# A change to a kernel

A Trainium2 kernel in Tile for eight cores. Each change is traced through the code before it is run; then its result is given, and at the end why.

## The inputs

From the reference program:

~~~python
kernel_name = 'mk_seq_postln_d1_jaxref_r8_8279a6'
~~~

The reference program's inputs, by name, type and shape, before any split over the cores:

~~~text
L0_attn_hidden_states: bfloat16 [8, 512, 256]
L0_attn_Wq: bfloat16 [256, 256]
L0_attn_Wk: bfloat16 [256, 256]
L0_attn_Wv: bfloat16 [256, 256]
L0_attn_Wo: bfloat16 [256, 256]
L0_attn_Wg1: bfloat16 [8, 256]
L0_attn_Wg2: bfloat16 [256, 8]
L0_attn_o_norm_weight: bfloat16 [8]
L0_ffn_shared_w1: bfloat16 [2, 256, 176]
L0_ffn_shared_b1: bfloat16 [2, 176]
L0_ffn_shared_w2: bfloat16 [2, 176, 256]
L0_ffn_shared_b2: bfloat16 [2, 256]
L0_ffn_routed_w1: bfloat16 [16, 256, 176]
L0_ffn_routed_b1: bfloat16 [16, 176]
L0_ffn_routed_w2: bfloat16 [16, 176, 256]
L0_ffn_routed_b2: bfloat16 [16, 256]
L0_ffn_centroids: bfloat16 [16, 256]
L0_ffn_bias: bfloat16 [16]
~~~

## The kernel

This version passes the check below. Lines that stand in the diff are not repeated here, as marked.

~~~python
import numpy as np
import concourse.bass as bass
import concourse.tile as tile
from concourse import mybir
F32 = mybir.dt.float32
BF = mybir.dt.bfloat16
ALU = mybir.AluOpType
ACTF = mybir.ActivationFunctionType
AX = mybir.AxisListType
PSUM = bass.MemoryType.PSUM
P = 128
NT = 4
H = 32
BIG = 1.0e30
SCALE = float(1.0 / np.sqrt(8.0))
def input_shard_spec():
    return {"L0_attn_hidden_states": (("core_a", "core_b", "hbm"), None, None)}
def _const_table():
    p = np.arange(P)
    cols = {}
    parts = []
    at = 0
    def add(name, a):
        nonlocal at
        a = np.asarray(a, np.float32).reshape(P, -1)
        cols[name] = (at, at + a.shape[1])
        at += a.shape[1]
        parts.append(a)
    inv = 1.0 / 10000.0 ** (np.arange(0, 8, 2, dtype=np.float32) / 8.0)
    rot = np.zeros((P, NT, 16), np.float32)
    for j in range(NT):
        ang = (j * P + p).astype(np.float32)[:, None] * inv[None, :].astype(np.float32)
        rot[:, j, 0:4] = rot[:, j, 4:8] = np.cos(ang)
# ... lines 34 to 40 stand in the diff
    for j in range(NT):
        for n in range(16):
            kc[:, j, n] = np.where(4 * j + p // 32 == n, -BIG, 0.0)
        kc[:, j, 16] = 1.0
    add("kc", kc)
    q = np.arange(P)
    add("qsel", np.where((p[:, None] < 4) & (q[None, :] // 32 == p[:, None]), 1.0, 0.0))
    gm = np.zeros((P, NT, 16), np.float32)
    for j in range(NT):
        for r in range(4):
            gm[r, j, 4 * j + r + 1:] = -BIG
            gm[r, j, 4 * j + r] = BIG
    add("gm", gm)
    add("exp8", np.where((p[:, None] < 16) & (q[None, :] // 8 == p[:, None]), 0.125, 0.0))
    add("ones2", np.where(p[:, None] < 2, 1.0, 0.0) * np.ones((1, P)))
    return np.concatenate(parts, 1), cols
def bc(ap, shape):
    return ap.to_broadcast(shape)
def kernel(tc, ins, outs):
    nc = tc.nc
    pe, dve, act, pool = nc.tensor, nc.vector, nc.scalar, nc.gpsimd
    def full(h):
        return h[tuple(slice(None) for _ in h.shape)]
    A = lambda n: full(ins["L0_attn_" + n])
    M = lambda n: full(ins["L0_ffn_" + n])
    x_d = A("hidden_states")
    out_d = outs[0]
    table, cols = _const_table()
    table_d = nc.inline_tensor(table)
# ... lines 70 to 93 stand in the diff
        with nc.allow_non_contiguous_dma(reason="352 biases"):
# ... lines 95 to 220 stand in the diff
            t2 = wp.tile([P, 64, 2, 4], F32, name="rt2")
            b4 = bq[:].rearrange("p (h d) -> p h d", d=8)
            b5 = bq[:].rearrange("p (h t d) -> p h t d", t=2, d=4)
# ... lines 224 to 260 stand in the diff
                          skip_group_check=True)
# ... lines 262 to 352 stand in the diff
            act.activation(e[:], b[:], ACTF.Exp, scale=-1.0)
            dve.tensor_scalar(e[:], e[:], 1.0, None, ALU.add)
            sc = wp.tile([P, 16], F32, name="sc")
            dve.reciprocal(sc[:], e[:])
# ... lines 357 to 362 stand in the diff
            dve.tensor_reduce(dn[:], gt[:], axis=AX.X, op=ALU.add)
            dve.tensor_scalar(dn[:], dn[:], 1e-8, None, ALU.max)
# ... lines 365 to 407 stand in the diff
                (recv,) = cc.sems
# ... lines 409 to 436 stand in the diff
~~~

## The check

Each version is built for the chip and then run in the instruction-level simulator with its race detector on. The run must end, and the outputs must be finite and agree with the reference within bounds. A version can fail by a data race, a semaphore race, a deadlock, NaN or inf, wrong values, a read of memory that it has not written, or a refusal by the build. The simulator fills memory that was never written with NaN and refuses most reads of bytes that still belong to an earlier tile. Tile gives a tile its slot at its first write; tiles of one tag take their slots in the order in which the code first writes them, while other ready work may be reordered; a deadlock over slots is found when the kernel is built.

## Change 1, to the kernel above

~~~diff
--- before.py
+++ after.py
@@ -34,7 +34,6 @@
         rot[:, j, 8:12] = -np.sin(ang)
         rot[:, j, 12:16] = np.sin(ang)
     add("rot", rot)
-    add("ident", np.eye(P))
     add("avg", (p[:, None] // 32 == np.arange(4)[None, :]) / 32.0)
     add("hmask", (p[:, None] // 8 == np.arange(16)[None, :]))
     kc = np.zeros((P, NT, 24), np.float32)
@@ -70,24 +69,32 @@
     with tc.sbuf_pool(name="const", bufs=1) as cp, \
             tc.sbuf_pool(name="work", bufs=2) as wp, \
             tc.tile_pool(name="ps", bufs=1, space=PSUM) as pp:
+        act.preload_act_table_set("natural_log_exp_and_others")
         xin = cp.tile([P, NT, 256], BF, name="xin")
-        nc.sync.dma_start(out=xin[:], in_=x_d[0].rearrange("(j p) d -> p j d", p=P))
+        xv = x_d[0].rearrange("(j p) d -> p j d", p=P)
+        wraw = cp.tile([P, 4, 2, 256], BF, name="wraw")
         cst = cp.tile([P, table.shape[1]], F32, name="cst")
-        nc.scalar.dma_start(out=cst[:], in_=table_d[:, :])
-        wraw = cp.tile([P, 4, 2, 256], BF, name="wraw")
-        for n, w in enumerate(("Wq", "Wk", "Wv", "Wo")):
-            (nc.sync if n % 2 else nc.scalar).dma_start(
-                out=wraw[:, n], in_=A(w).rearrange("(t p) i -> p t i", p=P))
+        rot_w = cols["rot"][1]
+        def load_w(q, n, w):
+            q.dma_start(out=wraw[:, n], in_=A(w).rearrange("(t p) i -> p t i", p=P))
+        nc.sync.dma_start(out=xin[:, 0], in_=xv[:, 0])
+        load_w(nc.scalar, 0, "Wq")
+        load_w(nc.sync, 1, "Wk")
+        nc.scalar.dma_start(out=cst[:, :rot_w], in_=table_d[:, :rot_w])
+        load_w(nc.sync, 2, "Wv")
         wg1 = cp.tile([8, 256], BF, name="wg1")
-        nc.sync.dma_start(out=wg1[:], in_=A("Wg1")[:, :])
+        nc.scalar.dma_start(out=wg1[:], in_=A("Wg1")[:, :])
         wg2 = cp.tile([P, 2, 8], BF, name="wg2")
         nc.sync.dma_start(out=wg2[:], in_=A("Wg2").rearrange("(t p) r -> p t r", p=P))
+        nc.scalar.dma_start(out=cst[:, rot_w:], in_=table_d[:, rot_w:])
+        nc.sync.dma_start(out=xin[:, 1:], in_=xv[:, 1:])
+        load_w(nc.sync, 3, "Wo")
         onw8 = cp.tile([P, 8], BF, name="onw8")
-        nc.scalar.dma_start(out=onw8[:], in_=A("o_norm_weight")[None, :].to_broadcast([P, 8]))
+        nc.sync.dma_start(out=onw8[:], in_=A("o_norm_weight")[None, :].to_broadcast([P, 8]))
         rbias = cp.tile([P, 16], BF, name="rbias")
-        nc.scalar.dma_start(out=rbias[:], in_=M("bias")[None, :].to_broadcast([P, 16]))
+        nc.sync.dma_start(out=rbias[:], in_=M("bias")[None, :].to_broadcast([P, 16]))
         cen = cp.tile([16, 256], BF, name="cen")
-        nc.scalar.dma_start(out=cen[:], in_=M("centroids")[:, :])
+        nc.sync.dma_start(out=cen[:], in_=M("centroids")[:, :])
         b1r = cp.tile([P, 22], BF, name="b1r")
         nc.sync.dma_start(out=b1r[:], in_=M("routed_b1").flatten().rearrange("(p j) -> p j", p=P))
         sb1r = cp.tile([88, 4], BF, name="sb1r")
@@ -95,126 +102,150 @@
             nc.sync.dma_start(out=sb1r[:], in_=M("shared_b1").flatten().rearrange("(q p) -> p q", p=88))
         rb2 = cp.tile([P, 256], BF, name="rb2")
         sb2 = cp.tile([P, 256], BF, name="sb2")
-        pool.memset(rb2[:], 0.0)
-        pool.memset(sb2[:], 0.0)
+        dve.memset(rb2[:], 0.0)
+        dve.memset(sb2[:], 0.0)
         nc.sync.dma_start(out=rb2[0:16, :], in_=M("routed_b2")[:, :])
         nc.sync.dma_start(out=sb2[0:2, :], in_=M("shared_b2")[:, :])
         w1 = cp.tile([P, 2, 16, 176], BF, name="w1")
         w2 = cp.tile([P, 22, 256], BF, name="w2")
         w1s = cp.tile([P, 2, 2, 176], BF, name="w1s")
         w2s = cp.tile([88, 4, 256], BF, name="w2s")
-        nc.sync.dma_start(out=w1s[:], in_=M("shared_w1").rearrange("n (p t) f -> p n t f", t=2))
-        nc.sync.dma_start(out=w2s[:], in_=M("shared_w2").rearrange("n (q p) d -> p (n q) d", p=88))
-        for e in range(0, 16, 4):
-            for t in range(2):
-                nc.sync.dma_start(out=w1[:, t, e:e + 4],
-                                  in_=M("routed_w1")[e:e + 4].rearrange("e (p t) f -> p t e f", t=2)[:, t])
         w2v = M("routed_w2").rearrange("e f d -> (e f) d").rearrange("(p j) d -> p j d", p=P)
         nc.sync.dma_start(out=w2[:, 0:11], in_=w2v[:, 0:11])
         nc.sync.dma_start(out=w2[:, 11:22], in_=w2v[:, 11:22])
+        for e in range(0, 16, 4):
+            for t in range(2):
+                nc.sync.dma_start(out=w1[:, t, e:e + 4],
+                                  in_=M("routed_w1")[e:e + 4].rearrange("e (p t) f -> p t e f", t=2)[:, t])
+        nc.sync.dma_start(out=w1s[:], in_=M("shared_w1").rearrange("n (p t) f -> p n t f", t=2))
+        nc.sync.dma_start(out=w2s[:], in_=M("shared_w2").rearrange("n (q p) d -> p (n q) d", p=88))
         def C(name):
             a, b = cols[name]
             return cst[:, a:b]
-        ident = C("ident")
         rot = C("rot").rearrange("p (j c) -> p j c", j=NT)
         avg = C("avg")
         hmask = C("hmask")
+        kcv = C("kc").rearrange("p (j c) -> p j c", j=NT)
         identb = cp.tile([P, P], BF, name="identb")
-        dve.tensor_copy(identb[:], ident)
+        ident = cp.tile([P, P], F32, name="ident")
         gmb = cp.tile([P, NT, 16], BF, name="gmb")
-        pool.tensor_copy(gmb[:], C("gm").rearrange("p (j n) -> p j n", j=NT))
         qselb = cp.tile([P, P], BF, name="qselb")
-        pool.tensor_copy(qselb[:], C("qsel"))
         exp8b = cp.tile([P, P], BF, name="exp8b")
-        pool.tensor_copy(exp8b[:], C("exp8"))
         ones2b = cp.tile([P, P], BF, name="ones2b")
-        pool.tensor_copy(ones2b[:], C("ones2"))
         qaug = [cp.tile([P, H, 32], BF, name=f"qaug{j}") for j in range(NT)]
         kaug = [cp.tile([P, H, 32], BF, name=f"kaug{j}") for j in range(NT)]
         qaT = [cp.tile([P, 8, P], BF, name=f"qaT{j}") for j in range(NT)]
         kaT = [cp.tile([P, 8, P], BF, name=f"kaT{j}") for j in range(NT)]
         vaug = [cp.tile([P, H, 9], BF, name=f"vaug{j}") for j in range(NT)]
-        kcv = C("kc").rearrange("p (j c) -> p j c", j=NT)
-        for j in range(NT):
-            pool.tensor_copy(kaug[j][:, :, 8:32], bc(kcv[:, j][:, None, :], [P, H, 24]))
-            pool.memset(qaug[j][:, :, 8:32], 0.0)
-            pool.memset(vaug[j][:, :, 8:9], 1.0)
-        def ps_bank(dt=F32, shape=(P, 512), tag="mm", bufs=2):
-            return pp.tile(list(shape), dt, name="t_" + tag, tag=tag, bufs=bufs)
-        xT = cp.tile([P, 2, NT * P], BF, name="xT")
-        for t in range(2):
-            b = ps_bank(BF, (P, NT * P))
-            for j in range(NT):
-                pe.transpose(b[:, j * P:(j + 1) * P], xin[:, j, t * P:(t + 1) * P], identb[:])
-            act.copy(xT[:, t], b[:])
+        xT = cp.tile([P, 2, NT, P], BF, name="xT")
         wT = cp.tile([P, 2, 4, 256], BF, name="wT")
-        for n in range(3):
-            b = ps_bank(BF, (P, 2, 256))
-            for t in range(2):
-                for o in range(2):
-                    pe.transpose(b[:, t, o * P:(o + 1) * P], wraw[:, n, o, t * P:(t + 1) * P], identb[:])
-            dve.tensor_copy(wT[:, :, n], b[:])
-        wg2T = cp.tile([8, 256], BF, name="wg2T")
-        b = ps_bank(BF, (P, 2, P))
-        for t in range(2):
-            pe.transpose(b[:8, t], wg2[:, t], identb[:])
-        act.copy(wg2T[:], b[:8].rearrange("p t q -> p (t q)"))
-        b = ps_bank(F32, (P, 2, 256))
-        for t in range(2):
-            pe.matmul(b[:, t], wg1[:, t * P:(t + 1) * P], wg2T[:], start=True, stop=True)
-        act.copy(wT[:, :, 3], b[:])
         woT = cp.tile([P, 2, 256], BF, name="woT")
-        def late_setup():
-            onwc = cp.tile([P, 8], F32, name="onwc")
-            dve.tensor_copy(onwc[:], onw8[:])
-            b = ps_bank(BF, (P, 2, 256))
-            onb = cp.tile([P, 2, 256], BF, name="onb")
-            dve.tensor_tensor(onb[:].rearrange("p o (h d) -> p (o h) d", d=8),
-                              wraw[:, 3].rearrange("p o (h d) -> p (o h) d", d=8),
-                              bc(onwc[:, None, :], [P, 64, 8]), ALU.mult)
-            for t in range(2):
-                for o in range(2):
-                    pe.transpose(b[:, t, o * P:(o + 1) * P], onb[:, o, t * P:(t + 1) * P], identb[:])
-            dve.tensor_copy(woT[:], b[:])
         cenT = cp.tile([P, 2, 16], F32, name="cenT")
-        b1f = cp.tile([P, 22], F32, name="b1f")
         nb1 = cp.tile([P, 22], F32, name="nb1")
         sb1 = cp.tile([88, 4], F32, name="sb1")
         rbf = cp.tile([P, 16], F32, name="rbf")
         c8 = cp.tile([P, 256], BF, name="c8")
         diag = cp.tile([P, 22, P], BF, name="diag")
+        kmT = cp.tile([P, 2, 16], F32, name="kmT")
+        eps = cp.tile([P, 1], F32, name="eps")
+        fin = cp.tile([P, NT, 256], BF, name="fin")
+        allout = cp.tile([P, NT, 8, 256], BF, name="allout")
+        qk = [None] * NT
+        lsg = [None] * NT
+        x1 = [None] * NT
+        x1T = [None] * NT
+        G = [None] * NT
+        opsum = [None] * NT
+        def bank(dt=F32, shape=(P, 512), tag="mm", bufs=2):
+            return pp.tile(list(shape), dt, name="t_" + tag, tag=tag, bufs=bufs)
+        def copy(eng, out, in_):
+            (act.copy if eng is act else eng.tensor_copy)(out, in_)
+        def consts():
+            dve.memset(ident[:], 1.0)
+            pool.affine_select(out=ident[:], in_=ident[:], pattern=[[1, P]], compare_op=ALU.is_equal,
+                               fill=0.0, base=0, channel_multiplier=-1)
+            pool.tensor_copy(identb[:], ident[:])
+            dve.memset(kmT[:], 0.0)
+            dve.memset(eps[:], 1e-5)
+            dve.memset(qaug[0][:, :, 8:32], 0.0)
+            dve.memset(vaug[0][:, :, 8:9], 1.0)
+        def fill(j):
+            pool.tensor_copy(kaug[j][:, :, 8:32], bc(kcv[:, j][:, None, :], [P, H, 24]))
+            if j:
+                pool.memset(qaug[j][:, :, 8:32], 0.0)
+                pool.memset(vaug[j][:, :, 8:9], 1.0)
+        def consts2():
+            pool.tensor_copy(gmb[:], C("gm").rearrange("p (j n) -> p j n", j=NT))
+            pool.tensor_copy(qselb[:], C("qsel"))
+            pool.tensor_copy(exp8b[:], C("exp8"))
+            pool.tensor_copy(ones2b[:], C("ones2"))
+        def x_transposed(j, eng):
+            b = bank(BF, (P, 2, P))
+            for t in range(2):
+                pe.transpose(b[:, t], xin[:, j, t * P:(t + 1) * P], identb[:])
+            copy(eng, xT[:, :, j], b[:])
+        def w_transposed(n, eng):
+            b = bank(BF, (P, 2, 256))
+            for t in range(2):
+                for o in range(2):
+                    pe.transpose(b[:, t, o * P:(o + 1) * P], wraw[:, n, o, t * P:(t + 1) * P], identb[:])
+            copy(eng, wT[:, :, n], b[:])
+        def wg_transposed():
+            wg2T = cp.tile([8, 256], BF, name="wg2T")
+            b = bank(BF, (P, 2, P))
+            for t in range(2):
+                pe.transpose(b[:8, t], wg2[:, t], identb[:])
+            act.copy(wg2T[:], b[:8].rearrange("p t q -> p (t q)"))
+            yield
+            b = bank(F32, (P, 2, 256))
+            for t in range(2):
+                pe.matmul(b[:, t], wg1[:, t * P:(t + 1) * P], wg2T[:], start=True, stop=True)
+            act.copy(wT[:, :, 3], b[:])
+            yield
+        def wo_setup():
+            onb = cp.tile([P, 2, 256], BF, name="onb")
+            pool.tensor_tensor(onb[:].rearrange("p o (h d) -> p (o h) d", d=8),
+                               wraw[:, 3].rearrange("p o (h d) -> p (o h) d", d=8),
+                               bc(onw8[:, None, :], [P, 64, 8]), ALU.mult)
+            yield
+            yield
+            b = bank(BF, (P, 2, 256))
+            for t in range(2):
+                for o in range(2):
+                    pe.transpose(b[:, t, o * P:(o + 1) * P], onb[:, o, t * P:(t + 1) * P], identb[:])
+            dve.tensor_copy(woT[:], b[:])
+            yield
         def moe_setup():
             cenf = cp.tile([16, 256], F32, name="cenf")
-            dve.tensor_copy(cenf[:], cen[:])
-            b = ps_bank(F32, (P, 2, 16))
+            pool.tensor_copy(cenf[:], cen[:])
+            pool.tensor_scalar(nb1[:], b1r[:], -1.0, None, ALU.mult)
+            pool.tensor_copy(sb1[:], sb1r[:])
+            pool.tensor_copy(rbf[:], rbias[:])
+            yield
+            b = bank(F32, (P, 2, 16))
             for t in range(2):
                 pe.transpose(b[:, t], cenf[:, t::2], ident[:16, :16])
             dve.tensor_copy(cenT[:], b[:])
-            dve.tensor_copy(b1f[:], b1r[:])
-            dve.tensor_scalar(nb1[:], b1r[:], -1.0, None, ALU.mult)
-            dve.tensor_copy(sb1[:], sb1r[:])
-            dve.tensor_copy(rbf[:], rbias[:])
+            yield
+        def bias_setup():
             for k in range(0, 22, 2):
                 pool.tensor_tensor(diag[:, k:k + 2], bc(identb[:, None, :], [P, 2, P]),
                                    bc(b1r[:, k:k + 2, None], [P, 2, P]), ALU.mult)
-            b = ps_bank(F32, (P, 256))
+                if k % 4 == 2:
+                    yield
+        def bias_setup2():
+            b = pp.tile([P, 256], F32, name="yacc", tag="y", bufs=1)
             pe.matmul(b[:], exp8b[:], rb2[:], start=True, stop=False)
             for k in range(22):
                 pe.matmul(b[:], diag[:, k], w2[:, k], start=False, stop=(k == 21))
+                if k % 4 == 3:
+                    yield
             dve.tensor_copy(c8[:], b[:])
-        kmT = cp.tile([P, 2, 16], F32, name="kmT")
-        dve.memset(kmT[:], 0.0)
-        qk = [None] * NT
-        sg = [None] * NT
-        def proj(j):
-            bq = ps_bank(F32, (P, 512))
-            bv = ps_bank(F32, (P, 512))
-            for t in range(2):
-                lhs = xT[:, t, j * P:(j + 1) * P]
-                pe.matmul(bq[:], lhs, wT[:, t, 0:2], start=(t == 0), stop=(t == 1))
-            for t in range(2):
-                lhs = xT[:, t, j * P:(j + 1) * P]
-                pe.matmul(bv[:], lhs, wT[:, t, 2:4], start=(t == 0), stop=(t == 1))
+            yield
+        def proj(j, evac):
+            bq = bank()
+            for t in range(2):
+                pe.matmul(bq[:], xT[:, t, j], wT[:, t, 0:2], start=(t == 0), stop=(t == 1))
             f = wp.tile([P, 64, 8], F32, name="qkf", bufs=NT)
             qk[j] = f
             t1 = wp.tile([P, 64, 8], F32, name="rt1")
@@ -224,37 +255,50 @@
             dve.tensor_tensor(t1[:], b4, bc(rot[:, j, None, 0:8], [P, 64, 8]), ALU.mult)
             dve.tensor_tensor(t2[:, :, 0], b5[:, :, 1], bc(rot[:, j, None, 8:12], [P, 64, 4]), ALU.mult)
             dve.tensor_tensor(t2[:, :, 1], b5[:, :, 0], bc(rot[:, j, None, 12:16], [P, 64, 4]), ALU.mult)
-            dve.tensor_tensor(f[:], t1[:], t2[:].rearrange("p h t d -> p h (t d)"), ALU.add)
-            pool.tensor_copy(kaug[j][:, :, 0:8], f[:, 32:64])
-            pool.tensor_copy(qaug[j][:, :, 0:8], f[:, 0:32])
+            t2f = t2[:].rearrange("p h t d -> p h (t d)")
+            dve.tensor_tensor(kaug[j][:, :, 0:8], t1[:, 32:64], t2f[:, 32:64], ALU.add)
+            dve.tensor_tensor(qaug[j][:, :, 0:8], t1[:, 0:32], t2f[:, 0:32], ALU.add)
+            pool.tensor_tensor(f[:], t1[:], t2f, ALU.add)
+            yield
+            bv = bank()
+            for t in range(2):
+                pe.matmul(bv[:], xT[:, t, j], wT[:, t, 2:4], start=(t == 0), stop=(t == 1))
             act.copy(vaug[j][:, :, 0:8], bv[:, 0:256].rearrange("p (h d) -> p h d", d=8))
-            e = wp.tile([P, 256], F32, name="sge")
-            act.activation(e[:], bv[:, 256:512], ACTF.Exp, scale=-1.0)
-            dve.tensor_scalar(e[:], e[:], 1.0, None, ALU.add)
-            s = wp.tile([P, 256], F32, name="sg", bufs=NT)
-            dve.reciprocal(s[:], e[:])
-            sg[j] = s
-            b = ps_bank(BF, (P, 8, P))
+            l = wp.tile([P, 256], F32, name="lsg", bufs=NT)
+            act.activation(l[:], bv[:, 256:512], ACTF.Exp, scale=-1.0)
+            act.activation(l[:], l[:], ACTF.Ln, bias=1.0)
+            lsg[j] = l
+            yield
+            b = bank(BF, (P, 8, P))
             for g in range(8):
                 pe.transpose(b[:, g], kaug[j][:, 4 * g:4 * g + 4].rearrange("p h c -> p (h c)"), identb[:])
-            act.copy(kaT[j][:], b[:])
-            b = ps_bank(F32, (P, 2, 4))
+            copy(evac, kaT[j][:], b[:])
+            yield
+            b = bank(F32, (P, 2, 4))
             for t in range(2):
                 pe.matmul(b[:, t], f[:, 32 + 16 * t:48 + 16 * t].rearrange("p h d -> p (h d)"),
                           avg, start=True, stop=True)
             dve.tensor_copy(kmT[:, :, 4 * j:4 * j + 4], b[:])
-        def gate(j):
+            yield
+        def q_transposed(j, evac):
+            b = bank(BF, (P, 8, P))
+            for g in range(8):
+                pe.transpose(b[:, g], qaug[j][:, 4 * g:4 * g + 4].rearrange("p h c -> p (h c)"), identb[:])
+            copy(evac, qaT[j][:], b[:])
+            yield
+        def gate(j, evac):
             n = 4 * (j + 1)
-            b = ps_bank(F32, (P, 2, P))
-            for t in range(2):
-                pe.transpose(b[:, t], qk[j][:, 16 * t:16 * t + 16].rearrange("p h d -> p (h d)"), ident)
+            b = bank(F32, (P, 2, P))
+            for t in range(2):
+                pe.transpose(b[:, t], qk[j][:, 16 * t:16 * t + 16].rearrange("p h d -> p (h d)"), ident[:])
             qT = wp.tile([P, 2, P], F32, name="qT")
             act.copy(qT[:], b[:])
             kbd = wp.tile([P, 2, 16, n], F32, name="kbd")
             for t in range(2):
                 dve.tensor_tensor(kbd[:, t], bc(kmT[:, t, None, 0:n], [P, 16, n]),
                                   bc(hmask[:, :, None], [P, 16, n]), ALU.mult)
-            b = ps_bank(F32, (P, 32, n))
+            yield
+            b = bank(F32, (P, 32, n))
             pe.matmul(b[:], qselb[:], bc(gmb[:, j, None, 0:n], [P, 32, n]), start=True, stop=True)
             for t in range(2):
                 pe.matmul(b[:, 16 * t:16 * t + 16], qT[:, t], kbd[:, t], start=False, stop=True,
@@ -262,91 +306,69 @@
             m8 = wp.tile([P, 32, 8], F32, name="m8")
             for h in range(H):
                 dve.max(m8[:, h], b[:, h])
+                if h % 8 == 7:
+                    yield
             dve.tensor_tensor(qaug[j][:, :, 8:8 + n], b[:], bc(m8[:, :, 3:4], [P, 32, n]), ALU.is_lt)
-        def attn(j):
-            b = ps_bank(BF, (P, 8, P))
-            for g in range(8):
-                pe.transpose(b[:, g], qaug[j][:, 4 * g:4 * g + 4].rearrange("p h c -> p (h c)"), identb[:])
-            act.copy(qaT[j][:], b[:])
-            o = pp.tile([P, H, 9], F32, name="o", tag="o", bufs=1)
-            nk = j + 1
-            hb = 4 // nk
-            for g0 in range(0, 8, hb):
-                for r0 in (0, 2):
-                    s = pp.tile([P, 2, 512], F32, name="s", tag="s", bufs=2)
-                    for a in range(hb):
-                        for i in range(nk):
-                            for b2 in range(2):
-                                r = r0 + b2
-                                pe.matmul(s[:, b2, (a * nk + i) * P:(a * nk + i + 1) * P],
-                                          kaT[i][32 * r:32 * r + 32, g0 + a],
-                                          qaT[j][32 * r:32 * r + 32, g0 + a],
-                                          start=True, stop=True)
-                    w = hb * nk * P
-                    pT = wp.tile([P, 2, hb, nk, P], BF, name="pT", bufs=4)
-                    act.activation(pT[:].rearrange("p b a i q -> p b (a i q)"), s[:, :, 0:w], ACTF.Exp, scale=SCALE)
-                    dg = pT[:, :, :, j].rearrange("p b a q -> p (b a) q")
-                    pool.affine_select(out=dg, in_=dg, pattern=[[0, 2 * hb], [1, P]], compare_op=ALU.is_ge,
-                                       fill=0.0, base=0, channel_multiplier=-1)
-                    for b2 in range(2):
-                        for a in range(hb):
-                            h = 4 * (g0 + a) + r0 + b2
-                            for i in range(nk):
-                                pe.matmul(o[:, h], pT[:, b2, a, i], vaug[i][:, h],
-                                          start=(i == 0), stop=(i == nk - 1))
-            return o
-        def rstd_of(out, in_, scale, bias):
-            act.activation(out, in_, ACTF.Ln, scale=scale, bias=bias)
-            act.activation(out, out, ACTF.Exp, scale=-0.5)
-        eps = cp.tile([P, 1], F32, name="eps")
-        dve.memset(eps[:], 1e-5)
-        zero = cp.tile([P, 1], F32, name="zero")
-        dve.memset(zero[:], 0.0)
-        x1 = [None] * NT
-        x1T = [None] * NT
-        G = [None] * NT
+            yield
+            yield
+            yield from q_transposed(j, evac)
         def layernorm(y, out):
             st = wp.tile([P, 6], F32, name="st")
             dve.bn_stats(st[:], y)
             mv = wp.tile([P, 2], F32, name="mv")
             dve.bn_aggr(mv[:], st[:])
             r = wp.tile([P, 1], F32, name="r")
-            rstd_of(r[:], mv[:, 1:2], 1.0, eps[:])
+            act.activation(r[:], mv[:, 1:2], ACTF.Ln, bias=eps[:])
+            act.activation(r[:], r[:], ACTF.Exp, scale=-0.5)
             dve.tensor_scalar(out, y, mv[:, 0:1], r[:], ALU.subtract, ALU.mult)
-        def post(j, o):
+        def post(j):
+            o = opsum[j]
             ob = wp.tile([P, H, 9], F32, name="ob")
             dve.tensor_copy(ob[:], o[:])
             sq = wp.tile([P, H, 9], F32, name="sq")
-            dve.tensor_tensor(sq[:], ob[:], ob[:], ALU.mult)
+            (dve if j == 3 else pool).tensor_tensor(sq[:], ob[:], ob[:], ALU.mult)
+            yield
             ss = wp.tile([P, H], F32, name="ss")
             dve.tensor_reduce(ss[:], sq[:, :, 0:8], axis=AX.X, op=ALU.add)
             u = wp.tile([P, H], F32, name="u")
             dve.scalar_tensor_tensor(u[:], sq[:, :, 8], 8.0e-6, ss[:], ALU.mult, ALU.add)
-            rstd_of(u[:], u[:], 0.125, zero[:])
-            on = wp.tile([P, H, 8], F32, name="on")
-            dve.tensor_tensor(on[:], ob[:, :, 0:8], bc(u[:, :, None], [P, H, 8]), ALU.mult)
+            act.activation(u[:], u[:], ACTF.Ln, scale=0.125)
+            yield
+            w = wp.tile([P, H, 8], F32, name="wl")
+            dve.scalar_tensor_tensor(w[:], bc(u[:, :, None], [P, H, 8]), 0.5,
+                                     lsg[j][:].rearrange("p (h d) -> p h d", d=8), ALU.mult, ALU.add)
+            act.activation(w[:], w[:], ACTF.Exp, scale=-1.0)
             ai = wp.tile([P, 256], BF, name="ai")
-            dve.tensor_tensor(ai[:], on[:].rearrange("p h d -> p (h d)"), sg[j][:], ALU.mult)
-            b = ps_bank(BF, (P, 2, P))
+            dve.tensor_tensor(ai[:].rearrange("p (h d) -> p h d", d=8), ob[:, :, 0:8], w[:], ALU.mult)
+            yield
+            yield
+            b = bank(BF, (P, 2, P))
             for t in range(2):
                 pe.transpose(b[:, t], ai[:, t * P:(t + 1) * P], identb[:])
             aT = wp.tile([P, 2, P], BF, name="aT")
             dve.tensor_copy(aT[:], b[:])
-            b = ps_bank(F32, (P, 256))
+            yield
+            b = bank(F32, (P, 256))
             for t in range(2):
                 pe.matmul(b[:], aT[:, t], woT[:, t], start=(t == 0), stop=(t == 1))
             y = wp.tile([P, 256], F32, name="y")
             dve.tensor_tensor(y[:], b[:], xin[:, j], ALU.add)
             x1[j] = wp.tile([P, 256], F32, name="x1", bufs=NT)
             layernorm(y[:], x1[j][:])
-            b = ps_bank(F32, (P, 2, P))
-            for t in range(2):
-                pe.transpose(b[:, t], x1[j][:, t::2], ident)
+            yield
+            yield
+            b = bank(F32, (P, 2, P))
+            for t in range(2):
+                pe.transpose(b[:, t], x1[j][:, t::2], ident[:])
             xf = wp.tile([P, 2, P], F32, name="xf")
+            x1T[j] = wp.tile([P, 2, P], BF, name="x1T", bufs=NT)
             dve.tensor_copy(xf[:], b[:])
-            x1T[j] = wp.tile([P, 2, P], BF, name="x1T", bufs=NT)
-            pool.tensor_copy(x1T[j][:], xf[:])
-            b = ps_bank(F32, (P, 16))
+            if j == 3:
+                dve.tensor_copy(x1T[j][:], b[:])
+            else:
+                pool.tensor_copy(x1T[j][:], xf[:])
+            yield
+            b = bank(F32, (P, 16))
             for t in range(2):
                 pe.matmul(b[:], xf[:, t], cenT[:, t], start=(t == 0), stop=(t == 1))
             e = wp.tile([P, 16], F32, name="e")
@@ -357,6 +379,7 @@
             dve.tensor_tensor(sc[:], sc[:], rbf[:], ALU.add)
             m8 = wp.tile([P, 8], F32, name="mr8")
             dve.max(m8[:], sc[:])
+            yield
             gt = wp.tile([P, 16], F32, name="gt")
             dve.scalar_tensor_tensor(gt[:], sc[:], m8[:, 3:4], sc[:], ALU.is_ge, ALU.mult)
             dn = wp.tile([P, 1], F32, name="dn")
@@ -365,43 +388,55 @@
             dve.reciprocal(dn[:], dn[:])
             g8 = wp.tile([P, 16, 8], BF, name="g8")
             dve.tensor_scalar(g8[:], bc(gt[:, :, None], [P, 16, 8]), dn[:], None, ALU.mult)
-            b = ps_bank(BF, (P, P))
+            yield
+            yield
+            b = bank(BF, (P, P))
             pe.transpose(b[:], g8[:].rearrange("p e a -> p (e a)"), identb[:])
             G[j] = wp.tile([P, P], BF, name="G", bufs=NT)
             dve.tensor_copy(G[j][:], b[:])
-        fin = cp.tile([P, NT, 256], BF, name="fin")
-        allout = cp.tile([P, NT, 8, 256], BF, name="allout")
+            yield
         def moe(j):
             y = pp.tile([P, 256], F32, name="yacc", tag="y", bufs=1)
-            first = True
-            for k0 in range(0, 22, 4):
-                ks = range(k0, min(k0 + 4, 22))
-                b = ps_bank(F32, (P, 4, P))
-                for k in ks:
-                    for t in range(2):
-                        pe.matmul(b[:, k - k0], w1[:, t].rearrange("p e (a k) -> p (e a) k", k=22)[:, :, k],
-                                  x1T[j][:, t], start=(t == 0), stop=(t == 1))
-                h = wp.tile([P, 4, P], BF, name="h", bufs=3)
-                for k in ks:
-                    dve.scalar_tensor_tensor(h[:, k - k0], b[:, k - k0], nb1[:, k:k + 1], G[j][:], ALU.max, ALU.mult)
-                for k in ks:
-                    pe.matmul(y[:], h[:, k - k0], w2[:, k], start=first, stop=False)
-                    first = False
-            b = ps_bank(F32, (P, 4, P))
-            for k in range(4):
-                for t in range(2):
-                    pe.matmul(b[:88, k], w1s[:, k // 2, t, (k % 2) * 88:(k % 2) * 88 + 88], x1T[j][:, t],
-                              start=(t == 0), stop=(t == 1))
-            h = wp.tile([P, 4, P], BF, name="h", bufs=3)
-            for k in range(4):
-                dve.tensor_scalar(h[:88, k], b[:88, k], sb1[:, k:k + 1], 0.0, ALU.add, ALU.max)
-            for k in range(4):
-                pe.matmul(y[:], h[:88, k], w2s[:, k], start=False, stop=False)
+            pending = []
+            state = {"first": True}
+            def second(last=False):
+                h, lhs, rhs = pending.pop(0)
+                for a, w in zip(lhs, rhs):
+                    pe.matmul(y[:], a, w, start=state["first"], stop=False)
+                    state["first"] = False
+            for k0 in range(0, 26, 2):
+                b = bank(F32, (P, 2, P))
+                h = wp.tile([P, 2, P], BF, name="h", bufs=4)
+                if k0 < 22:
+                    for k in (k0, k0 + 1):
+                        for t in range(2):
+                            pe.matmul(b[:, k - k0], w1[:, t].rearrange("p e (a k) -> p (e a) k", k=22)[:, :, k],
+                                      x1T[j][:, t], start=(t == 0), stop=(t == 1))
+                    for k in (k0, k0 + 1):
+                        dve.scalar_tensor_tensor(h[:, k - k0], b[:, k - k0], nb1[:, k:k + 1], G[j][:],
+                                                 ALU.max, ALU.mult)
+                    pending.append((h, [h[:, 0], h[:, 1]], [w2[:, k0], w2[:, k0 + 1]]))
+                else:
+                    q = k0 - 22
+                    for k in (0, 1):
+                        for t in range(2):
+                            pe.matmul(b[:88, k], w1s[:, q // 2, t, k * 88:k * 88 + 88], x1T[j][:, t],
+                                      start=(t == 0), stop=(t == 1))
+                    for k in (0, 1):
+                        dve.tensor_scalar(h[:88, k], b[:88, k], sb1[:, q + k:q + k + 1], 0.0, ALU.add, ALU.max)
+                    pending.append((h, [h[:88, 0], h[:88, 1]], [w2s[:, q], w2s[:, q + 1]]))
+                if len(pending) > 2:
+                    second()
+                yield
+            while pending:
+                second()
+                yield
             pe.matmul(y[:], ones2b[:], sb2[:], start=False, stop=False)
             pe.matmul(y[:], G[j][:], c8[:], start=False, stop=True)
             z = wp.tile([P, 256], F32, name="z")
             dve.scalar_tensor_tensor(z[:], x1[j][:], 2.0, y[:], ALU.mult, ALU.add)
             layernorm(z[:], fin[:, j])
+            yield
         groups = [list(range(8))]
         def send(j):
             with tc.collective(replica_groups=groups, shared_outs=[allout[:, j]], sems=1) as cc:
@@ -409,28 +444,118 @@
                 cc.remote_dma_broadcast_einops(allout[:, j], fin[:, j], remote_sem=recv, repeat="R p f -> S p R f")
                 cc.wait_inc(recv, 16, acquire=[allout[:, j]])
             nc.sync.dma_start(out=out_d[:, j * P:(j + 1) * P, :].rearrange("b p d -> p b d"), in_=allout[:, j])
-        proj(0)
-        o0 = attn(0)
-        proj(1)
-        gate(1)
-        late_setup()
-        moe_setup()
-        post(0, o0)
-        o1 = attn(1)
-        proj(2)
-        gate(2)
-        post(1, o1)
-        moe(0)
-        o2 = attn(2)
-        proj(3)
-        gate(3)
-        send(0)
-        moe(1)
-        post(2, o2)
-        o3 = attn(3)
-        send(1)
-        moe(2)
-        send(2)
-        post(3, o3)
-        moe(3)
-        send(3)
+            yield
+        class Stream:
+            def __init__(self):
+                self.q = []
+            def add(self, *gens):
+                self.q.extend(gens)
+            def step(self, n=1):
+                for _ in range(n):
+                    while self.q:
+                        try:
+                            next(self.q[0])
+                            break
+                        except StopIteration:
+                            self.q.pop(0)
+            def drain(self):
+                while self.q:
+                    self.step()
+        def wait(n):
+            for _ in range(n):
+                yield
+        s1, s2 = Stream(), Stream()
+        lag = []
+        def pv():
+            j, pT, heads, nk, last = lag.pop(0)
+            if opsum[j] is None:
+                opsum[j] = pp.tile([P, H, 9], F32, name="o", tag="o", bufs=1)
+            o = opsum[j]
+            for h, b2, a in heads:
+                for i in range(nk):
+                    pe.matmul(o[:, h], pT[:, b2, a, i], vaug[i][:, h], start=(i == 0), stop=(i == nk - 1))
+            return last
+        def attention(j, n1, n2, on_last):
+            nk = j + 1
+            hb = 4 // nk
+            slots = [(g0, r0) for g0 in range(0, 8, hb) for r0 in (0, 2)]
+            for g0, r0 in slots:
+                s = pp.tile([P, 2, 512], F32, name="s", tag="s", bufs=2)
+                for a in range(hb):
+                    for i in range(nk):
+                        for b2 in range(2):
+                            r = r0 + b2
+                            pe.matmul(s[:, b2, (a * nk + i) * P:(a * nk + i + 1) * P],
+                                      kaT[i][32 * r:32 * r + 32, g0 + a], qaT[j][32 * r:32 * r + 32, g0 + a],
+                                      start=True, stop=True)
+                w = hb * nk * P
+                pT = wp.tile([P, 2, hb, nk, P], BF, name="pT", bufs=4)
+                act.activation(pT[:].rearrange("p b a i q -> p b (a i q)"), s[:, :, 0:w], ACTF.Exp, scale=SCALE)
+                dg = pT[:, :, :, j].rearrange("p b a q -> p (b a) q")
+                pool.affine_select(out=dg, in_=dg, pattern=[[0, 2 * hb], [1, P]], compare_op=ALU.is_ge,
+                                   fill=0.0, base=0, channel_multiplier=-1)
+                heads = [(4 * (g0 + a) + r0 + b2, b2, a) for b2 in range(2) for a in range(hb)]
+                lag.append((j, pT, heads, nk, (g0, r0) == slots[-1]))
+                if len(lag) > 2:
+                    if pv():
+                        on_last(j - 1)
+                s1.step(n1)
+                s2.step(n2)
+        with tc.manual_schedule(engines={mybir.EngineType.PE, mybir.EngineType.Activation,
+                                         mybir.EngineType.DVE, mybir.EngineType.Pool}):
+            consts()
+            x_transposed(0, act)
+            w_transposed(0, dve)
+            w_transposed(1, act)
+            fill(0)
+            p0 = proj(0, dve)
+            next(p0)
+            w_transposed(2, act)
+            for _ in wg_transposed():
+                pass
+            x_transposed(1, act)
+            fill(1)
+            p1 = proj(1, dve)
+            next(p1)
+            next(p0)
+            next(p0)
+            for _ in q_transposed(0, dve):
+                pass
+            consts2()
+            next(p0)
+            next(p1)
+            for j in (2, 3):
+                x_transposed(j, act)
+                fill(j)
+            s1.add(p1, gate(1, dve))
+            attention(0, 2, 0, None)
+            s1.drain()
+            s1.add(proj(2, act), gate(2, act))
+            s2.add(wo_setup(), moe_setup(), bias_setup())
+            def on_last(j):
+                if j == 0:
+                    s1.add(post(0))
+                elif j == 1:
+                    s1.add(post(1))
+                else:
+                    s1.add(post(2))
+            attention(1, 2, 1, on_last)
+            s1.q, rest = [g for g in s1.q], None
+            s1.drain()
+            s1.add(proj(3, act), gate(3, act))
+            s2.add(bias_setup2(), moe(0))
+            attention(2, 2, 1, on_last)
+            s1.drain()
+            s2.add(send(0), moe(1), send(1), moe(2), send(2))
+            attention(3, 1, 2, on_last)
+            while lag:
+                pv()
+                s2.step(2)
+            s1.add(post(3))
+            while s1.q:
+                s1.step()
+                s2.step()
+            s2.drain()
+            for g in (moe(3), send(3)):
+                for _ in g:
+                    pass
~~~

### Trace

1. Hunks in order.
 - Table: the "ident" column goes.
 - Loads: split and moved between the sync and scalar queues; `cst` arrives in two pieces, `xin` in two; an activation table preload is added.
 - Constants: `ident` is built by `memset` and `affine_select`. Bias memsets move to DVE.
 - `proj`, `gate`, `post`, `moe` and the setups become generators. `sg` becomes `lsg`, holding Ln(1+Exp).
 - `moe` goes in pairs with `h` bufs=4, and `bias_setup2` takes PSUM tag "y".
 - `attention` lags its value matmuls by two items through `lag`/`pv`. Streams `s1`, `s2` interleave the generators, all under `tc.manual_schedule` for PE, Activation, DVE and Pool. PSUM tags: mm (2), s (2), o (1), y (1).

2. PSUM space. `s` is [P, 2, 512] F32 = 4096 bytes, two banks, times 2 = 4. mm has 2 slots of one bank; the largest, (P, 8, P) BF, is 2048 bytes. "o" is 288 × 4 = 1152 bytes, one bank. "y" is one bank. The total is 4 + 2 + 1 + 1 = 8, exactly the 8 banks of 2 KiB that the Trainium skill gives under PSUM.

3. Loads. `rot` is the first `add`, so `cols["rot"][1]` is the width of the first piece, and `cst[:, rot_w:]` covers the rest (avg, hmask, kc, qsel, gm, exp8, ones2). `xin[:, 0]` and `xin[:, 1:]` cover all four j. Wq, Wk, Wv and Wo each have one `load_w`. Is a reader of `C("ident")` left? `gate` and `post` now use `ident[:]`, `moe_setup` uses `ident[:16, :16]`; none is left.

4. Identity. `dve.memset(ident[:], 1.0)` comes first, then `affine_select` keeps q − p == 0 and fills 0.0 elsewhere: an identity. `identb` is copied from it before the first transpose. Pool operands here are SBUF, which suits an engine without PSUM access.

5. New Pool operands. `pool.tensor_tensor(f[:], t1[:], t2f, ALU.add)` reads SBUF work tiles; `onb`, `nb1`, `sq` and `diag` are also in SBUF. No Pool instruction printed touches PSUM.

6. Arithmetic in `post`. sigmoid = exp(−ln(1+exp(−v))) and rstd = exp(−0.5·u) with u = Ln(0.125·ss...). The code forms 0.5·u + lsg and takes Exp with scale −1: rstd × sigmoid, as before. Splitting the rotary sum into `kaug`, `qaug` and `f` gives the same values.

7. Opening sequence. `p0` step 1 needs wT 0 and 1, both written. Its step 2 needs wT 2 and 3; `w_transposed(2)` and `wg_transposed()` precede it. Step 3 writes `kaT[0]`, `q_transposed(0)` writes `qaT[0]`, and step 4 writes `kmT`. `qaug[0][:, :, 8:32]` is zeroed in `consts`, and `kaug[0]` tails by `fill(0)`. Nothing is read before a writer exists.

8. mm slots across yields. `gate` keeps its score bank `b` over four yields of the max loop. Every other mm user opens and finishes its bank inside one step. At most one is held while another cycles through the second slot, so two slots suffice. Tag "y" is used only in `s2` until the end, in sequence: `bias_setup2` copies to `c8` before `moe(0)` writes its `y`.

9. `pT` bufs=4: `lag` holds at most three items, so at most three are live. `h` bufs=4: `pending` reaches three. Both close.

10. Tag "o", bufs=1. Writer: `pe.matmul(o[:, h], ...)` in `pv`. The only reader is `dve.tensor_copy(ob[:], o[:])`, the first work of `post(j)`. Question: is that copy always emitted before the next j's first `pv` writes the single slot?
 Attention(0): nk=1, hb=4, so slots are g0 in {0, 4} × r0 in {0, 2} = 4. `pv` runs on trips 3 and 4, leaving two j=0 items in `lag`. Then `s1.drain()` runs and `s1.add(proj(2, act), gate(2, act))`.
 Attention(1): nk=2, hb=2, 8 slots, n1=2.
 Trip 1: `pv` takes j=0 item 3, not last; `s1` takes 2 steps.
 Trip 2: `pv` takes j=0 item 4, last; `on_last(0)` does `s1.add(post(0))`, appending at the end of the queue, and `s1` takes 2 more steps.
 Trip 3: `pv` takes j=1 item 1; `opsum[1]` is None, so a new "o" tile is made and written.

11. How far is `s1` then? `proj` has 4 yields: after the rotary part, after the v part, after `kaT`, after `kmT`. `gate` has 1 + 4 + 2 + 1 = 8. `post(0)` therefore starts only after 12 steps. Four steps have been taken when trip 3 writes o[1]. The `ob` copy of o[0] comes at step 13: trip 7, since trips 1 to 6 consume 12 steps.

12. Does that late copy close a cycle? o[1]'s first matmul needs the slot of o[0], freed only after its last accessor, the DVE `ob` copy. Under `manual_schedule` DVE and PE are listed engines, read as keeping written order. In DVE order, `dve.max(m8[:, h], b[:, h])` of `gate(2)` stands before the `ob` copy. Its bank `b` is filled by `pe.matmul(b[:], qselb[:], ...)`, emitted in trip 3's `s1.step(2)`, after `pv`. On PE that matmul stands behind o[1]'s matmul. So: PE o[1] matmul waits for DVE `ob` copy, behind DVE `max`, behind PE gate matmul, behind the o[1] matmul. That is a cycle with no free second slot.

13. Could the copy be hoisted? Only if the listed engines were free to reorder; the name of the block and its engine set speak against that. The body of `manual_schedule` is not shown, which leaves some doubt.

14. Same place later. Attention(2) starts with `s1` holding `proj(3)` and `gate(3)`, and `post(1)` lands behind them, repeating the fault. In attention(3) `s1` is empty, so `post(2)` makes its copy in trip 2 before trip 3's `pv`; that one is sound. After the loop, `post(3)` follows the drained `lag`.

15. Sends. `send(j)` follows `moe(j)` in `s2`, and `fin[:, j]` is written at the end of `moe(j)`. The middle collective lines (`cc.sems` body) are only partly printed; the printed order of users is unchanged.

16. Weighing. Space, operands, values and first reads close. The one fault is the single "o" slot: o[1] is written in trip 3 while the read of o[0] is emitted in trip 7 behind work that needs PE to pass that write. It is certain in fixed engine order, and a slot deadlock is found when the kernel is built, ahead of any value. The forecast is a deadlock.

Verdict before the run: it deadlocks (chance of passing: 7 in 100).

### Result

The version deadlocked.

~~~text
concourse.bass_interp.DeadlockException: Deadlock detected!
Tile o_541 (needed by I-542, InstMatmult from kernel.py::476) is waiting for a slot of tag 'o' (without tag= or offset=, a tile's tag is its name) of pool 'ps' (bufs=1); all of that tag's slots are held by o_390.
If the tiles on a line above must be live at the same time, raise bufs= for their tag or give some of them another tag.
Core 0, ins I-543, InstMatmult from kernel.py::476 deadlocked waiting for instruction I-542, InstMatmult from kernel.py::476 to start in instruction I-543
Core 0, ins I-544, InstMatmult from kernel.py::476 deadlocked waiting for instruction I-543, InstMatmult from kernel.py::476 to start in instruction I-544
Core 0, ins I-548, InstMatmult from kernel.py::476 deadlocked waiting for instruction I-543, InstMatmult from kernels/tile_own_5
~~~

## Trying a fix

Steps 10 to 12 found this, and step 14 its repeat for `post(1)`. The waiting tile `o_541`, of which I-542 is by all signs the first matmul, is `opsum[1]`; `o_390` is `opsum[0]`. The repair must emit each `ob` copy inside `on_last`, ahead of the next trip's `pv`.

~~~diff
--- before.py
+++ after.py
@@ -534,10 +534,7 @@
             s2.add(wo_setup(), moe_setup(), bias_setup())
             def on_last(j):
-                if j == 0:
-                    s1.add(post(0))
-                elif j == 1:
-                    s1.add(post(1))
-                else:
-                    s1.add(post(2))
+                g = post(j)
+                next(g)
+                s1.add(g)
             attention(1, 2, 1, on_last)
             s1.q, rest = [g for g in s1.q], None
~~~

The first step of `post` now follows the last value matmul of its tile, so the `ob` copy waits only for earlier PE work and frees the slot before the next tile's matmul. `ob` and `sq` stay live longer, one tile each against two slots, and no PSUM is added. `post(2)` still writes `G[2]` before `moe(2)` starts. The main risk is a fault the deadlock hid, in the sends or the manual order. Chance of passing: 77 in 100.

The patched version passed the check.

The pass confirms that emitting the first step of `post` in `on_last` breaks the cycle for `post(0)` and `post(1)`, and that no hidden fault showed in the sends or the manual order; the patched version was not run on a chip. The patch cures the fault. It gives up queueing for that step, so the `sq` product moves up with the copy. The try says that the copy must be emitted inside `on_last`; that is too strict. With `post(j)` put at the head of `s1`, the same trip's `s1.step(n1)` would also emit the copy ahead of the next `pv`.

## Why change 1 failed

With one slot and a fixed engine order, a tile's last reader must be written ahead of any work on its own engine that waits, through another engine, for the next tile's first write. The rule comes from the code and the message. The older kernel kept it by plain order: `post(0, o0)` stood before `o1 = attn(1)`, and `post(1, o1)` before `o2 = attn(2)`.

On a chip. The build stops while the instructions are being ordered, so no program exists and nothing reaches a chip.

The trace in hindsight. Steps 10 to 12 decided it, and their counts hold: 4 + 8 steps ahead of `post(0)`, the new "o" tile in trip 3, the copy in trip 7.

Step 12 took written engine order under `manual_schedule` from its name, and step 13 kept that as a doubt. The deadlock bears the reading out, though the message prints only the PE side.

Step 15 is wrong that the collective lines are only partly printed: the diff and the kernel's line `(recv,) = cc.sems` together show the whole body of `send`. It is also loose on j=3, since `moe(3)` and `send(3)` run after `s2.drain()`, outside `s2`. Neither point touches the deadlock.

The repeat that step 14 saw for `post(1)` in attention(2) was never reported by itself, because the build stopped first. The patched version removes it with the same lines in `on_last`.

To carry over. When a change turns straight code into queued generators under a manual schedule, take each tag with `bufs=1` and check that its tile's last reader is emitted before the next tile's first write, counting queue steps rather than the order of `add` calls.
